# Softmax denominators moved from TensorE to a GpSimd add tree, group 1's first-norm refinement moved to VectorE, and the shared-expert to expert-block hand-over staggered by one quad

A Trainium2 kernel in raw Bass, reviewed for correctness before it was run.

## The reference

~~~python
import numpy as np
import jax
import jax.numpy as jnp
def _softmax(x, axis=-1):
    return jax.nn.softmax(x, axis=axis)
def _gelu(x):
    return jax.nn.gelu(x, approximate=True)
def _silu(x):
    return jax.nn.silu(x)
def _sigmoid(x):
    return jax.nn.sigmoid(x)
def _layernorm(x, axis=-1, eps=1e-05):
    m = jnp.mean(x, axis=axis, keepdims=True)
    v = jnp.var(x, axis=axis, keepdims=True)
    return (x - m) / jnp.sqrt(v + eps)
def _scatter_add(tgt, idx, src, axis=0):
    return tgt.at[idx].add(src)
def _segment_sum(src, seg, n):
    return jax.ops.segment_sum(src, seg, n)
kernel_name = 'mk_xattn_ffn_d1_seqx_r8_9951dc'
def setup_inputs(seed: int=0):
    np.random.seed(seed)
    _w = jnp.asarray
    def _rec_inputs():
        import jax
        import jax.numpy as jnp
        _rk = jax.random.key(seed)
        x = -0.000125 + 0.9999 * jax.random.normal(jax.random.fold_in(_rk, 1), (32, 64, 128), jnp.float32)
        _lenS = 64 - jax.random.randint(jax.random.fold_in(_rk, 7), (32,), 0, max(1, 64 // 4) + 1, jnp.int32)
        _lenS2 = 64 - jax.random.randint(jax.random.fold_in(_rk, 8), (32,), 0, max(1, 64 // 4) + 1, jnp.int32)
        _ctx_1024P = jax.random.normal(jax.random.fold_in(_rk, 11), (32, 16, 128), jnp.float32)
        _ctx_1024c = jax.random.dirichlet(jax.random.fold_in(_rk, 511), 0.3 * jnp.ones((16,), jnp.float32), (32, 64))
        _ctx_1024t = jnp.einsum('bsk,bkd->bsd', _ctx_1024c, _ctx_1024P)
        _ctx_1024t = _ctx_1024t * jax.lax.rsqrt(jnp.mean(jnp.square(_ctx_1024t)) + 1e-12) * 0.953939
        ctx_1024 = -1.52775e-05 + 0.999936 * (_ctx_1024t + 0.3 * jax.random.normal(jax.random.fold_in(_rk, 611), (32, 64, 128), jnp.float32))
        return (x, ctx_1024)
    x, ctx_1024 = _rec_inputs()
    def _L0_xattn_setup():
        import jax, jax.numpy as jnp
        import numpy as np
        D_MODEL = 128
        HEAD_SIZE = 128
        CONTEXT_SIZE = 128
        key = jax.random.key(seed)
        kq, kk, kv, kwq, kwk, kwv = jax.random.split(key, 6)
        B, S = (32, 128)
        scale = 1.0 / np.sqrt(D_MODEL)
        return {'query': jax.random.normal(kq, (B, S, D_MODEL), dtype=jnp.float32), 'key': jax.random.normal(kk, (B, S, D_MODEL), dtype=jnp.float32), 'value': jax.random.normal(kv, (B, S, D_MODEL), dtype=jnp.float32), 'w_q': jax.random.normal(kwq, (D_MODEL, HEAD_SIZE), dtype=jnp.float32) * scale, 'w_k': jax.random.normal(kwk, (D_MODEL, HEAD_SIZE), dtype=jnp.float32) * scale, 'w_v': jax.random.normal(kwv, (D_MODEL, HEAD_SIZE), dtype=jnp.float32) * scale, 'mask': 1}
    _L0_xattn_all = _L0_xattn_setup()
    _L0_xattn_in = {k: v for k, v in _L0_xattn_all.items() if k in ('w_q', 'w_k', 'w_v')}
    del _L0_xattn_all
    def _L0_ffn_setup():
        import jax, jax.numpy as jnp
        import numpy as np
        D_MODEL = 128
        N_EXPERTS = 8
        TOP_K = 2
        HIDDEN = 4 * D_MODEL
        key = jax.random.key(seed)
        ks = jax.random.split(key, 6)
        B, S = (2, 256)
        x = jax.random.normal(ks[0], (B, S, D_MODEL), dtype=jnp.float32)
        shared_w1 = jax.random.normal(ks[1], (HIDDEN, D_MODEL), dtype=jnp.float32) * 0.02
        shared_w2 = jax.random.normal(ks[2], (D_MODEL, HIDDEN), dtype=jnp.float32) * 0.02
        experts_w1 = jax.random.normal(ks[3], (N_EXPERTS, HIDDEN, D_MODEL), dtype=jnp.float32) * 0.02
        experts_w2 = jax.random.normal(ks[4], (N_EXPERTS, D_MODEL, HIDDEN), dtype=jnp.float32) * 0.02
        gate_w = jax.random.normal(ks[5], (N_EXPERTS, D_MODEL), dtype=jnp.float32) * 0.02
        return {'x': x, 'shared_w1': shared_w1, 'shared_w2': shared_w2, 'experts_w1': experts_w1, 'experts_w2': experts_w2, 'gate_w': gate_w}
    _L0_ffn_all = _L0_ffn_setup()
    _L0_ffn_in = {k: v for k, v in _L0_ffn_all.items() if k in ('shared_w1', 'shared_w2', 'experts_w1', 'experts_w2', 'gate_w')}
    del _L0_ffn_all
    return {'x': x, 'ctx_1024': ctx_1024, 'L0_xattn_w_q': _L0_xattn_in['w_q'], 'L0_xattn_w_k': _L0_xattn_in['w_k'], 'L0_xattn_w_v': _L0_xattn_in['w_v'], 'L0_ffn_shared_w1': _L0_ffn_in['shared_w1'], 'L0_ffn_shared_w2': _L0_ffn_in['shared_w2'], 'L0_ffn_experts_w1': _L0_ffn_in['experts_w1'], 'L0_ffn_experts_w2': _L0_ffn_in['experts_w2'], 'L0_ffn_gate_w': _L0_ffn_in['gate_w']}
def reference(x, ctx_1024, L0_xattn_w_q, L0_xattn_w_k, L0_xattn_w_v, L0_ffn_shared_w1, L0_ffn_shared_w2, L0_ffn_experts_w1, L0_ffn_experts_w2, L0_ffn_gate_w):
    import jax
    import jax.numpy as jnp
    def _L0_xattn_ref(query, key, value, w_q, w_k, w_v, mask):
        import jax, jax.numpy as jnp
        import numpy as np
        D_MODEL = 128
        HEAD_SIZE = 128
        CONTEXT_SIZE = 128
        q = jnp.einsum('bsd,dh->bsh', query, w_q)
        k = jnp.einsum('bsd,dh->bsh', key, w_k)
        v = jnp.einsum('bsd,dh->bsh', value, w_v)
        scale = 1.0 / np.sqrt(query.shape[-1]).astype(np.float32)
        scores = jnp.einsum('bqh,bkh->bqk', q, k) * scale
        if mask:
            S = scores.shape[1]
            causal = jnp.tril(jnp.ones((S, S), dtype=bool))
            scores = jnp.where(causal, scores, -jnp.inf)
        attn = jax.nn.softmax(scores, axis=-1)
        out = jnp.einsum('bqk,bkh->bqh', attn, v)
        return out
    def _L0_ffn_ref(x, shared_w1, shared_w2, experts_w1, experts_w2, gate_w):
        import jax, jax.numpy as jnp
        import numpy as np
        D_MODEL = 128
        N_EXPERTS = 8
        TOP_K = 2
        HIDDEN = 4 * D_MODEL
        B, S, D = x.shape
        T = B * S
        x_flat = x.reshape(T, D)
        shared = jnp.einsum('td,dh->th', x_flat, shared_w1.T)
        shared = jnp.einsum('th,hd->td', jax.nn.silu(shared), shared_w2.T)
        gate_logits = x_flat @ gate_w.T
        top_k_gates, top_k_idx = jax.lax.top_k(gate_logits, TOP_K)
        top_k_gates = jax.nn.softmax(top_k_gates, axis=1)
        gates = jnp.zeros((T, N_EXPERTS), dtype=x.dtype)
        gates = gates.at[jnp.arange(T)[:, None], top_k_idx].set(top_k_gates)
        h = jnp.einsum('td,ehd->teh', x_flat, experts_w1)
        expert_out = jnp.einsum('teh,edh->ted', jax.nn.silu(h), experts_w2)
        selected = jnp.einsum('ted,te->td', expert_out, gates)
        return (shared + selected).reshape(B, S, D)
    x = x + _L0_xattn_ref(_layernorm(x, axis=-1), ctx_1024, ctx_1024, L0_xattn_w_q, L0_xattn_w_k, L0_xattn_w_v, 1)
    x = x + _L0_ffn_ref(_layernorm(x, axis=-1), L0_ffn_shared_w1, L0_ffn_shared_w2, L0_ffn_experts_w1, L0_ffn_experts_w2, L0_ffn_gate_w)
    return x
_drawn_inputs = setup_inputs
def setup_inputs(seed=0):
    import zlib
    import numpy as np
    out = dict(_drawn_inputs(seed))
    spreads = {}
    factors = {}
    for name, (base, spread) in spreads.items():
        noise = np.random.default_rng([zlib.crc32(name.encode()), seed]).standard_normal(out[name].shape)
        drawn = base * np.exp(spread * noise) if base else spread * noise
        out[name] = jnp.asarray(drawn.astype(out[name].dtype))
    for name, factor in factors.items():
        out[name] = (out[name] * factor).astype(out[name].dtype)
    return out
~~~

## The kernel before

This version passed the check below.

Parts that the change does not touch are left out, as marked.

~~~python
from contextlib import ExitStack
import concourse.bass as bass
from concourse import mybir
P = 128
F32 = mybir.dt.float32
I32 = mybir.dt.int32
U32 = mybir.dt.uint32
BF16 = mybir.dt.bfloat16
ALU = mybir.AluOpType
ACT = mybir.ActivationFunctionType
AX_X = mybir.AxisListType.X
EPS = 1e-5
MASKED = -1.0e35
TAKEN = -3.0e38
RSQRT_MAGIC = float(0x5F3759DF)
ROW = 132
NOWHERE = 1 << 20
WARM_UPS = 6
IDENT_STEPS = 2
U = 3
def expert_blocks(tokens, experts):
    return 2 * tokens // P + experts - 1
def build(nc, x_rows, x_cols, ctx_cols, w_small, w1_cols, w2_cols, out_rows, routed, picked):
    _, TILES, D = x_rows.shape
    T = TILES * P
    NE = w1_cols.shape[1] - 1
    HID = w1_cols.shape[2]
    HC = HID // P
    S = 64
    GT = 8
    GROUPS = TILES // GT
    QT = 4
    QUADS = TILES // QT
    QW = QT * P
    QG = GT // QT
    SCALE = 1.0 / D ** 0.5
    REGION = T + P
    BLOCKS = expert_blocks(T, NE)
    SPARE = BLOCKS - 2 * T // P
    TURNS = BLOCKS // U
    assert BLOCKS == TURNS * U
    with ExitStack() as ctx:
        def sb(name, shape, dt=F32):
            return ctx.enter_context(nc.sbuf_tensor(name, shape, dt))
        def sem(name):
            return ctx.enter_context(nc.semaphore(name))
        x_sb = sb("x_sb", [P, TILES, D])
        xT_sb = sb("xT_sb", [P, T])
        cT_sb = sb("cT_sb", [P, T])
        w_sb = sb("w_sb", [P, w_small.shape[1]])
        wq_sb, wk_sb, wv_sb = (w_sb[:, k * D:(k + 1) * D] for k in range(3))
        gw_sb = w_sb[:, 3 * D:3 * D + NE]
        w1_sb = sb("w1_sb", [P, NE + 1, HID])
        w2_sb = sb("w2_sb", [P, NE + 1, HC, D])
        ident = sb("ident", [P, P])
        ident_b = sb("ident_b", [P, P], BF16)
        causal = sb("causal", [P, S], BF16)
        centre = sb("centre", [P, P])
        ones_f = sb("ones_f", [P, 1])
        ones_b = sb("ones_b", [P, P], BF16)
        before = sb("before", [P, P], BF16)
        rank_key = sb("rank_key", [P, GT, NE])
        region_start = sb("region_start", [P, GT, NE])
        block_no = sb("block_no", [1, BLOCKS])
        ones8 = sb("ones8", [1, NE])
        empty_row = sb("empty_row", [P, ROW])
        wq_c = sb("wq_c", [P, D])
        qk_w = sb("qk_w", [P, D])
        tT = sb("tT", [P, T])
        v_sb = sb("v_sb", [P, TILES, D])
        s_sb = sb("s_sb", [P, GROUPS, GT, S])
        s_max = sb("s_max", [P, GT])
        probs = sb("probs", [P, 2, GT, P])
        pT = sb("pT", [P, GT, P])
        rsum = sb("rsum", [P, GT])
        shift2 = sb("shift2", [P, TILES])
        stat = sb("stat", [P, TILES, 6])
        mv1 = sb("mv1", [P, TILES, 2])
        mv2 = sb("mv2", [P, TILES, 2])
        rstd1 = sb("rstd1", [P, TILES])
        rstd2 = sb("rstd2", [P, TILES])
        ve = sb("ve", [P, TILES])
        newton = sb("newton", [P, TILES])
        x2 = sb("x2", [P, TILES, D])
        sent = sb("sent", [P, TILES, 2, ROW])
        x2T = sb("x2T", [P, GT * P])
        x2nT = sb("x2nT", [P, T])
# ... lines 88 to 114 left out
        low_done = sb("low_done", [1, 1], I32)
        drained = sb("drained", [1, 1])
        dm = sb("dm", [P, TILES])
        dm2 = sb("dm2", [P, TILES, 2])
        e2 = sb("e2", [P, TILES, 2])
        e_sum = sb("e_sum", [P, TILES])
        gates = sb("gates", [P, TILES, 2])
        h_sb = sb("h_sb", [P, 2, HC, QW])
        acc = sb("acc", [P, TILES, D])
        xg = sb("xg", [P, U, ROW])
        xgT = sb("xgT", [P, U, P])
        w1_blk = sb("w1_blk", [P, U, HID])
        hT = sb("hT", [P, U, HID])
        y_sb = sb("y_sb", [P, U, D])
        goes_to = sb("goes_to", [P, BLOCKS], U32)
        y_in = [a[:].rearrange("p (i d) -> p i d", d=D) for a in (xT_sb, cT_sb)]
        banks = [ctx.enter_context(nc.psum_tensor(f"bank{i}", [P, 512], F32)) for i in range(8)]
        ps_t, ps_sums = (banks[0], banks[5]), banks[0]
        ps_s = (banks[1], banks[6])
        ps_pT = ps_x2nT = banks[2:4]
        ps_x2T = ((banks[1], banks[7]), banks[2:4])
        ps_o, ps_route = banks[4:6], banks[6]
        ps_v = (banks[7], banks[3], banks[0], banks[7])
        ps_up, ps_y = (banks[1], banks[7]), banks[4:6]
        ps_xg, ps_hT, ps_yb = banks[2], (banks[0], banks[3], banks[7]), banks[4:7]
        ld_w = sem("ld_w")
        ld_x = [sem(f"ld_x{i}") for i in range(QUADS)]
        ld_xT = [sem(f"ld_xT{i}") for i in range(QUADS)]
        ld_cT = [sem(f"ld_cT{i}") for i in range(QUADS)]
        ld_shared = sem("ld_shared")
        ld_experts = sem("ld_experts")
# ... lines 146 to 152 left out
        v_psum = sem("v_psum")
        v_sbuf = sem("v_sbuf")
        s_psum = sem("s_psum")
        s_read = sem("s_read")
        s_ready = sem("s_ready")
        exp_done = sem("exp_done")
        pT_psum = sem("pT_psum")
        pT_done = sem("pT_done")
        x2T_psum = sem("x2T_psum")
        x2T_done = sem("x2T_done")
        gw_psum = sem("gw_psum")
        gw_done = sem("gw_done")
        copied = sem("copied")
        x2nT_psum = sem("x2nT_psum")
        o_psum = sem("o_psum")
        sums_psum = sem("sums_psum")
        rsum_read = sem("rsum_read")
        x2_done = sem("x2_done")
        warm_data = sem("warm_data")
        guess1_done = sem("guess1_done")
        guess2_done = sem("guess2_done")
        norm1_known = sem("norm1_known")
        norm2_known = [sem(f"norm2_known{g}") for g in range(GROUPS)]
        x2n_done = sem("x2n_done")
        x2nT_done = sem("x2nT_done")
        l_psum = sem("l_psum")
        l_read = sem("l_read")
        chosen_done = sem("chosen_done")
        rank_psum = sem("rank_psum")
        rank_read = sem("rank_read")
        placed = sem("placed")
        sent_done = sem("sent_done")
        count_psum = sem("count_psum")
        tails_known = sem("tails_known")
# ... lines 187 to 208 left out
        def all_turns(eng, body, peeled=1):
# ... lines 210 to 215 left out
            for u in range(U):
                body((TURNS - 1) * U + u, TURNS - 1, u)
        def refine(E, link, dst, v, y):
            for _ in range(3):
                link(E.tensor_tensor(y, v, dst, ALU.mult))
# ... lines 221 to 229 left out
        def _(sp):
# ... lines 231 to 233 left out
            for g in range(GROUPS):
                quads = range(g * QG, (g + 1) * QG)
                for q in quads:
                    sp.dma_start(xT_sb[:, cols[q]], x_cols[:, cols[q]]).then_inc(ld_xT[q], 16)
                    sp.dma_start(x_sb[:, tiles[q], :], x_rows[:, tiles[q], :]).then_inc(ld_x[q], 16)
                for q in quads:
                    sp.dma_start(cT_sb[:, cols[q]], ctx_cols[:, cols[q]]).then_inc(ld_cT[q], 16)
# ... lines 241 to 267 left out
            for q in range(QUADS):
                sp.wait_ge(out_done, q + 1)
                sp.dma_start(out_rows[:, tiles[q], :], acc[:, tiles[q], :]).then_inc(stored, 16)
            sp.wait_ge(stored, 16 * QUADS)
        @block.gpsimd
        def _(pool):
            steps = [0]
            def link(ins):
                steps[0] += 1
                ins.then_inc(pool_step, 1)
                pool.wait_ge(pool_step, steps[0])
            G = nc.gpsimd
            link(G.memset(ident[:], 0.0))
            link(G.affine_select(out=ident[:], in_=ident[:], compare_op=ALU.not_equal, fill=1.0, base=0,
                                 pattern=[[-1, P]], channel_multiplier=1))
            link(G.memset(ident_b[:], 0.0))
            link(G.affine_select(out=ident_b[:], in_=ident_b[:], compare_op=ALU.not_equal, fill=1.0, base=0,
                                 pattern=[[-1, P]], channel_multiplier=1))
            link(G.memset(centre[:], -1.0 / D))
            link(G.affine_select(out=centre[:], in_=centre[:], compare_op=ALU.not_equal, fill=1.0 - 1.0 / D, base=0,
                                 pattern=[[-1, P]], channel_multiplier=1))
            link(G.memset(causal[:], 0.0))
            for b in range(2):
                rows = slice(b * S, (b + 1) * S)
                link(G.affine_select(out=causal[rows, :], in_=causal[rows, :], compare_op=ALU.is_ge,
                                     fill=MASKED, base=0, pattern=[[-1, S]], channel_multiplier=1))
            link(G.memset(ones_f[:], 1.0))
            G.memset(probs[:], 0.0).then_inc(consts_done, 1)
            pool.wait_ge(consts_done, 1)
            link(G.iota(rank_key[:], pattern=[[0, GT], [-1, NE]], base=NE, channel_multiplier=0,
                        allow_small_or_imprecise_dtypes=True))
            link(G.iota(region_start[:], pattern=[[0, GT], [REGION, NE]], base=0, channel_multiplier=0,
                        allow_small_or_imprecise_dtypes=True))
            link(G.iota(block_no[:], pattern=[[1, BLOCKS]], base=0, channel_multiplier=0,
                        allow_small_or_imprecise_dtypes=True))
            link(G.memset(ones8[:], 1.0))
            link(G.memset(ones_b[:], 1.0))
            link(G.affine_select(out=before[:], in_=ones_b[:], compare_op=ALU.is_gt, fill=0.0, base=0,
                                 pattern=[[1, P]], channel_multiplier=-1))
            link(G.memset(empty_row[:], 0.0))
            link(G.iota(empty_row[:, D:D + 1].bitcast(I32), pattern=[[0, 1]], base=NOWHERE, channel_multiplier=0))
            link(G.memset(sent[:, :, :, D + 1:ROW], 0.0))
            G.iota(sent[:, :, :, D].bitcast(I32), pattern=[[P, TILES], [T, 2]], base=0,
                   channel_multiplier=1).then_inc(route_consts, 1)
            tiles1, tiles2 = slice(GT, 2 * GT), slice(0, GT)
            pool.wait_ge(guess1_done, 1)
            refine(G, link, rstd1[:, tiles1], ve[:, tiles1], newton[:, tiles1])
            G.memset(drained[:], 0.0).then_inc(norm1_known, 1)
            pool.wait_ge(guess2_done, 1)
            refine(G, link, rstd2[:, tiles2], ve[:, tiles2], newton[:, tiles2])
            link(G.tensor_tensor(shift2[:, tiles2], mv2[:, tiles2, 0], rstd2[:, tiles2], ALU.mult))
            G.tensor_scalar(shift2[:, tiles2], shift2[:, tiles2], -1.0, None, ALU.mult).then_inc(norm2_known[0], 1)
            for g in range(GROUPS):
                pool.wait_ge(placed, g + 1)
                for k in range(2):
                    if k:
                        pool.wait_ge(copied, g + 1)
                    for i in range(g * GT, (g + 1) * GT):
                        if not k:
                            pool.wait_ge(x2n_done, i + 1)
                        G.indirect_dma_start(routed, bass.IndirectOffsetOnAxis(place[:, i, k:k + 1].bitcast(U32), 0),
                                             sent[:, i, k, :], None).then_inc(sent_done, 16)
            for b in range(BLOCKS):
                u = b % U
                pool.wait_ge(yb_ready, b + 1)
                G.indirect_dma_start(picked, bass.IndirectOffsetOnAxis(goes_to[:, b:b + 1], 0), y_sb[:, u, :], None,
                                     bounds_check=2 * T - 1, oob_is_err=False).then_inc(yb_sent[u], 16)
            for u in range(U):
                pool.wait_ge(yb_sent[u], 16 * TURNS)
            G.memset(drained[:], 1.0).then_inc(yb_ready, U)
        @block.tensor
        def _(pe):
            mm = nc.tensor.matmul
            pe.wait_ge(pool_step, IDENT_STEPS)
            for _ in range(WARM_UPS):
                mm(ps_v[0][:, 0:P], ident[:], ident[:], start=True, stop=True)
            pe.wait_ge(wq_centred, 1)
            mm(ps_o[0][:, 0:D], wq_c[:], wk_sb, start=True, stop=True).then_inc(qkw_psum, 1)
            def project_t(q):
                pe.wait_ge(ld_xT[q], 16)
                if q == 0:
                    pe.wait_ge(qkw_done, 1)
                if q >= 2:
                    pe.wait_ge(t_sbuf, q - 1)
                mm(ps_t[q % 2][:], qk_w[:], xT_sb[:, q * QW:(q + 1) * QW], start=True, stop=True).then_inc(t_psum, 1)
            def project_v(q):
                pe.wait_ge(ld_cT[q], 16)
                if q == 2:
                    pe.wait_ge(rsum_read, 1)
                elif q == 3:
                    pe.wait_ge(x2T_done, QG)
                for i in range(QT):
                    at = q * QW + i * P
                    last = mm(ps_v[q][:, i * D:(i + 1) * D], cT_sb[:, at:at + P], wv_sb, start=True, stop=True)
                last.then_inc(v_psum, 1)
            def score(g):
                pe.wait_ge(t_sbuf, QG * (g + 1))
                for q in range(QG * g, QG * (g + 1)):
                    pe.wait_ge(ld_cT[q], 16)
                mm(ps_s[g][:], ident_b[:], causal[:].unsqueeze(1).to_broadcast([P, GT, S]), start=True, stop=False)
                for i in range(GT):
                    for b in range(2):
                        at = (g * GT + i) * P + b * S
                        last = mm(ps_s[g][b * S:(b + 1) * S, i * S:(i + 1) * S], tT[:, at:at + S],
                                  cT_sb[:, at:at + S], start=False, stop=(i == GT - 1))
                last.then_inc(s_psum, 1)
            def transpose_probs(g):
                pe.wait_ge(exp_done, g + 1)
                pe.wait_ge(pT_done, QG * g) if g else pe.wait_ge(v_sbuf, 2)
                for q in range(QG):
                    for i in range(QT):
                        last = nc.tensor.transpose(ps_pT[q][:, i * P:(i + 1) * P], probs[:, g, q * QT + i, :], ident[:])
                    last.then_inc(pT_psum, 1)
            def attend(g):
                if g:
                    pe.wait_ge(v_sbuf, QUADS)
                else:
                    pe.wait_ge(t_sbuf, QUADS)
                for i in range(GT):
                    if i % QT == 0:
                        pe.wait_ge(pT_done, QG * g + i // QT + 1)
                    last = mm(ps_sums[:, i:i + 1], pT[:, i, :], ones_f[:], start=True, stop=True)
                last.then_inc(sums_psum, 1)
                if g:
                    rank(0)
                pe.wait_ge(v_sbuf, QG * (g + 1))
                if not g:
                    pe.wait_ge(gw_done, 1)
                for q in range(QG):
                    if g:
                        pe.wait_ge(x2_done, QG * (g - 1) + q + 1)
                    for i in range(q * QT, (q + 1) * QT):
                        last = mm(ps_o[q][:, (i % QT) * D:(i % QT + 1) * D], pT[:, i, :], v_sb[:, g * GT + i, :],
                                  start=True, stop=True)
                    last.then_inc(o_psum, 1)
            def transpose_x2(g):
                if g:
                    pe.wait_ge(x2nT_done, QG * g)
                else:
                    pe.wait_ge(s_read, 1)
                    pe.wait_ge(v_sbuf, 1)
                for q in range(QG):
                    pe.wait_ge(x2_done, QG * g + q + 1)
                    for i in range(QT):
                        last = nc.tensor.transpose(ps_x2T[g][q][:, i * P:(i + 1) * P], x2[:, g * GT + q * QT + i, :],
                                                   ident[:])
                    last.then_inc(x2T_psum, 1)
            def transpose_x2n(g):
                if g:
                    pe.wait_ge(x2T_done, QG * (g + 1))
                else:
                    pe.wait_ge(pT_done, QUADS)
                for q in range(QG):
                    pe.wait_ge(x2n_done, g * GT + (q + 1) * QT)
                    for i in range(QT):
                        last = nc.tensor.transpose(ps_x2nT[q][:, i * P:(i + 1) * P],
                                                   sent[:, g * GT + q * QT + i, 0, 0:D], ident[:])
                    last.then_inc(x2nT_psum, 1)
            def gate(g):
                if g:
                    pe.wait_ge(rank_read, g)
                else:
                    pe.wait_ge(s_read, GROUPS)
                for i in range(GT):
                    if i % QT == 0:
                        pe.wait_ge(x2T_done, QG * g + i // QT + 1)
                    last = mm(ps_route[:, i * NE:(i + 1) * NE], x2T[:, i * P:(i + 1) * P], gw_c[:],
                              start=True, stop=True)
                last.then_inc(l_psum, 1)
            def rank(g):
                pe.wait_ge(chosen_done, g + 1)
                at = GT * NE
# ... lines 440 to 446 left out
            def count():
                pe.wait_ge(rank_read, GROUPS)
                for t in range(TILES):
                    last = mm(ps_route[:, 0:NE], ones_b[:], chosen[:, t, :], start=(t == 0), stop=(t == TILES - 1))
                last.then_inc(count_psum, 1)
            def up(q, c0, c1):
                if q == 0 and c0 == 0:
                    pe.wait_ge(ld_shared, 32)
                    pe.wait_ge(x2T_done, QG)
                if c0 == 0:
                    pe.wait_ge(x2nT_done, q + 1)
                for c in range(c0, c1):
# ... lines 459 to 461 left out
                    mm(ps_up[n % 2][:], w1_sb[:, NE, c * P:(c + 1) * P], x2nT[:, q * QW:(q + 1) * QW],
                       start=True, stop=True).then_inc(h_psum, 1)
            def down(q):
                pe.wait_ge(h_sbuf, HC * (q + 1))
                if q >= 2:
                    pe.wait_ge(acc_done, q - 1)
                elif q == 0:
                    pe.wait_ge(x2_done, QUADS)
                for i in range(QT):
                    for c in range(HC):
# ... lines 472 to 477 left out
            pe.wait_ge(consts_done, 1)
            mm(ps_o[0][:, 0:NE], centre[:], gw_sb, start=True, stop=True).then_inc(gw_psum, 1)
            score(0)
            project_t(2)
# ... lines 482 to 503 left out
            for q in range(2, QUADS):
                up(q, 0, 2)
                down(q - 1)
                up(q, 2, HC)
            down(QUADS - 1)
            def turn_rows(b, turn, u):
                pe.wait_ge(ld_blk[u], 16 * (turn + 1))
                if not (isinstance(b, int) and b == 0):
                    pe.wait_ge(xgT_done, b)
                nc.tensor.transpose(ps_xg[:, 0:P], xg[:, u, 0:D], ident[:]).then_inc(xg_psum, 1)
            def block_up(b, u):
                pe.wait_ge(w1_ready, b + 1)
                for c in range(HC):
                    last = mm(ps_hT[u][:, c * P:(c + 1) * P], w1_blk[:, u, c * P:(c + 1) * P], xgT[:, u, :],
                              start=True, stop=True)
                last.then_inc(hT_psum, 1)
            def block_down(b, turn, u):
                e = pe.value_load(block_expert[0:1, bass.ds(b, 1)], min_val=0, max_val=NE)
                pe.wait_ge(hT_done, b + 1)
                if not (isinstance(turn, int) and turn == 0):
                    pe.wait_ge(yb_ready, b - U + 1)
                for c in range(HC):
                    last = mm(ps_yb[u][:, 0:D], hT[:, u, c * P:(c + 1) * P],
                              w2_sb[:, bass.ds(e, 1), c, :].rearrange("p a d -> p (a d)"),
                              start=(c == 0), stop=(c == HC - 1))
                last.then_inc(yb_psum, 1)
            pe.wait_ge(blocks_known, 1)
            pe.wait_ge(ld_experts, 32)
            pe.wait_ge(acc_done, QUADS)
            turn_rows(0, 0, 0)
            turn_rows(1, 0, 1)
            block_up(0, 0)
            def block(b, turn, u):
                last_turn = isinstance(b, int)
                if not last_turn or b + 2 < BLOCKS:
                    turn_rows(b + 2, turn + (u + 2) // U, (u + 2) % U)
                if not last_turn or b + 1 < BLOCKS:
                    block_up(b + 1, (u + 1) % U)
                block_down(b, turn, u)
            all_turns(pe, block)
        @block.scalar
        def _(act):
            A = nc.scalar.activation
            act.wait_ge(qkw_psum, 1)
            A(qk_w[:], ps_o[0][:, 0:D], ACT.Copy, scale=SCALE).then_inc(qkw_done, 1)
            def evacuate_t(q):
                act.wait_ge(t_psum, q + 1)
                A(tT[:, q * QW:(q + 1) * QW], ps_t[q % 2][:], ACT.Copy).then_inc(t_sbuf, 1)
            def evacuate_v(q):
                act.wait_ge(v_psum, q + 1)
                A(v_sb[:, q * QT:(q + 1) * QT, :], ps_v[q][:].rearrange("p (i d) -> p i d", i=QT),
                  ACT.Copy).then_inc(v_sbuf, 1)
            def softmax_exp(g):
                act.wait_ge(s_ready, g + 1)
                for b in range(2):
                    rows = slice(b * S, (b + 1) * S)
                    last = A(probs[rows, g, :, b * S:(b + 1) * S], s_sb[rows, g, :, :], ACT.Exp)
                last.then_inc(exp_done, 1)
            def evacuate_pT(g):
                for q in range(QG):
                    act.wait_ge(pT_psum, QG * g + q + 1)
                    if g and q == 0:
                        act.wait_ge(o_psum, QG * g)
                    A(pT[:, q * QT:(q + 1) * QT, :], ps_pT[q][:].rearrange("p (i q) -> p i q", i=QT),
                      ACT.Copy).then_inc(pT_done, 1)
            def evacuate_x2T(g):
                for q in range(QG):
                    act.wait_ge(x2T_psum, QG * g + q + 1)
                    if g and q == 0:
                        act.wait_ge(l_psum, g)
# ... lines 574 to 619 left out
            all_turns(act, block_hidden)
            act.wait_ge(dm_done, GROUPS)
            A(e2[:], dm2[:], ACT.Exp).then_inc(e2_done, 1)
            for u in range(U):
# ... lines 624 to 629 left out
        def _(dve):
            steps = [0]
            def link(ins):
                steps[0] += 1
                ins.then_inc(dve_step, 1)
                dve.wait_ge(dve_step, steps[0])
            V = nc.vector
            def guess(dst, var, v):
                link(V.tensor_scalar(v, var, EPS, None, ALU.add))
                link(V.tensor_scalar(dst.bitcast(I32), v.bitcast(I32), 1, None, ALU.logical_shift_right))
                return V.tensor_scalar(dst.bitcast(I32), dst.bitcast(I32), -1.0, RSQRT_MAGIC, ALU.mult, ALU.add)
            def rsqrt(dst, var, y, v):
                link(guess(dst, var, v))
                refine(V, link, dst, v, y)
            def statistics(src, mv, tiles):
                for i in tiles:
                    last = V.bn_stats(stat[:, i, :], src[:, i, :])
                link(last)
                for i in tiles:
                    last = V.bn_aggr(mv[:, i, :], stat[:, i, :])
                link(last)
            def norm1(g):
                tiles = slice(g * GT, (g + 1) * GT)
                for q in range(QG * g, QG * (g + 1)):
                    dve.wait_ge(ld_x[q], 16)
                    statistics(x_sb, mv1, range(q * QT, (q + 1) * QT))
                if g:
                    guess(rstd1[:, tiles], mv1[:, tiles, 1], ve[:, tiles]).then_inc(guess1_done, 1)
                else:
                    rsqrt(rstd1[:, tiles], mv1[:, tiles, 1], newton[:, tiles], ve[:, tiles])
            def softmax(g):
                dve.wait_ge(s_psum, g + 1)
                scores = ps_s[g][:].rearrange("p (i s) -> p i s", s=S)
                link(V.reduce_max(s_max[:], scores, AX_X))
                V.tensor_tensor(s_sb[:, g, :, :], scores, s_max[:].unsqueeze(2).to_broadcast([P, GT, S]),
                                ALU.subtract).then_inc(s_read, 1)
                dve.wait_ge(s_read, g + 1)
                if g:
                    dve.wait_ge(norm1_known, 1)
                V.tensor_tensor(s_sb[:, g, :, :], s_sb[:, g, :, :],
                                rstd1[:, g * GT:(g + 1) * GT].unsqueeze(2).to_broadcast([P, GT, S]),
                                ALU.mult).then_inc(s_ready, 1)
            def residual(g):
                dve.wait_ge(sums_psum, g + 1)
                V.reciprocal(rsum[:], ps_sums[:, 0:GT]).then_inc(rsum_read, 1)
                dve.wait_ge(rsum_read, g + 1)
                for q in range(QG):
                    dve.wait_ge(o_psum, QG * g + q + 1)
                    for i in range(q * QT, (q + 1) * QT):
                        last = V.scalar_tensor_tensor(x2[:, g * GT + i, :], ps_o[q][:, (i % QT) * D:(i % QT + 1) * D],
                                                      rsum[:, i:i + 1], x_sb[:, g * GT + i, :], ALU.mult, ALU.add)
                    last.then_inc(x2_done, 1)
            def statistics2(g):
                dve.wait_ge(x2_done, QG * (g + 1))
                statistics(x2, mv2, range(g * GT, (g + 1) * GT))
            def norm2(g):
                tiles = slice(g * GT, (g + 1) * GT)
                if g == 0:
                    guess(rstd2[:, tiles], mv2[:, tiles, 1], ve[:, tiles]).then_inc(guess2_done, 1)
                    return
                rsqrt(rstd2[:, tiles], mv2[:, tiles, 1], newton[:, tiles], ve[:, tiles])
                V.scalar_tensor_tensor(shift2[:, tiles], mv2[:, tiles, 0], -1.0, rstd2[:, tiles], ALU.mult,
                                       ALU.mult).then_inc(norm2_known[g], 1)
# ... lines 693 to 699 left out
            def choose(g):
                tiles = slice(g * GT, (g + 1) * GT)
                dve.wait_ge(l_psum, g + 1)
                V.tensor_copy(logits[:], ps_route[:, 0:GT * NE].rearrange("p (i e) -> p i e", e=NE)).then_inc(l_read, 1)
                dve.wait_ge(l_read, g + 1)
                link(V.reduce_max(m1[:], logits[:], AX_X))
                mark(first[:], logits, m1[:], key1[:])
                link(V.scalar_tensor_tensor(rest[:], first[:], TAKEN, logits[:], ALU.mult, ALU.add))
                link(V.reduce_max(m2[:], rest[:], AX_X))
                mark(second[:], rest, m2[:], key2[:])
                V.tensor_tensor(chosen[:, tiles, :], first[:], second[:], ALU.add).then_inc(chosen_done, 1)
                V.tensor_tensor(dm[:, tiles], m2[:], m1[:], ALU.subtract)
                link(V.tensor_tensor(best_is_low[:, tiles], key1[:], key2[:], ALU.is_gt))
            def gate_exponents(g):
                tiles = slice(g * GT, (g + 1) * GT)
                link(V.tensor_tensor(dm[:, tiles], dm[:, tiles], rstd2[:, tiles], ALU.mult))
                link(V.tensor_tensor(dm2[:, tiles, 1], dm[:, tiles], best_is_low[:, tiles], ALU.mult))
                V.tensor_tensor(dm2[:, tiles, 0], dm[:, tiles], dm2[:, tiles, 1], ALU.subtract).then_inc(dm_done, 1)
            def assign(g):
                dve.wait_ge(rank_psum, g + 1)
                ranks = ps_route[:, GT * NE:2 * GT * NE].rearrange("p (i e) -> p i e", e=NE)
                V.tensor_tensor(rest[:], ranks, region_start[:], ALU.add).then_inc(rank_read, 1)
                dve.wait_ge(rank_read, g + 1)
                link(V.tensor_tensor(tmp[:], chosen[:, g * GT:(g + 1) * GT, :], rest[:], ALU.mult))
                V.reduce_max(place_f[:, :, 1], tmp[:], AX_X)
# ... lines 725 to 727 left out
            def weigh():
                dve.wait_ge(e2_done, 1)
                link(V.tensor_tensor(e_sum[:], e2[:, :, 0], e2[:, :, 1], ALU.add))
                link(V.reciprocal(e_sum[:], e_sum[:]))
                link(V.tensor_tensor(gates[:], e2[:], e_sum[:].unsqueeze(2).to_broadcast([P, TILES, 2]), ALU.mult))
            def add_results(k, q):
                dve.wait_ge(ld_y[k][q], 16)
                for i in range(q * QT, (q + 1) * QT):
                    last = V.scalar_tensor_tensor(acc[:, i, :], y_in[k][:, i, :], gates[:, i, k:k + 1], acc[:, i, :],
                                                  ALU.mult, ALU.add)
                return last
            def copy_rows(g):
                tiles = slice(g * GT, (g + 1) * GT)
                dve.wait_ge(x2n_done, GT * (g + 1))
                V.tensor_copy(sent[:, tiles, 1, 0:D], sent[:, tiles, 0, 0:D]).then_inc(copied, 1)
            def plan_blocks():
                dve.wait_ge(count_psum, 1)
                counts = ps_route[0:1, 0:NE]
                link(V.tensor_scalar(count_i[:], counts, float(P - 1), None, ALU.add))
                V.tensor_tensor(tail_row[:], counts, region_start[0:1, 0, :], ALU.add).then_inc(tails_known, 1)
                link(V.tensor_scalar(nblk_i[:], count_i[:], P.bit_length() - 1, None, ALU.logical_shift_right))
                link(V.tensor_copy(nblk[:], nblk_i[:]))
# ... lines 750 to 758 left out
                V.scalar_tensor_tensor(block_row[:], block_no[:], float(P), row_f[:], ALU.mult,
                                       ALU.add).then_inc(blocks_known, 1)
            def add_shared(q):
                dve.wait_ge(y_psum, q + 1)
                tiles = slice(q * QT, (q + 1) * QT)
                V.tensor_tensor(acc[:, tiles, :], ps_y[q % 2][:].rearrange("p (i d) -> p i d", i=QT), x2[:, tiles, :],
                                ALU.add).then_inc(acc_done, 1)
            dve.wait_ge(ld_w, 16)
            statistics(wq_sb.unsqueeze(1), mv1, range(1))
            V.tensor_scalar(wq_c[:], wq_sb, mv1[:, 0, 0:1], None, ALU.subtract).then_inc(wq_centred, 1)
            dve.wait_ge(wq_centred, 1)
            norm1(0)
            softmax(0)
# ... lines 772 to 775 left out
            norm2(0)
            dve.wait_ge(route_consts, 1)
            choose(0)
            assign(0)
            residual(1)
            copy_rows(0)
            statistics2(1)
            norm2(1)
            choose(1)
            assign(1)
            add_shared(0)
            plan_blocks()
            copy_rows(1)
            dve.wait_ge(norm2_known[0], 1)
            gate_exponents(0)
            gate_exponents(1)
            add_shared(1); add_shared(2); add_shared(3)
            dve.wait_ge(blocks_known, 1)
            dve.wait_ge(ld_experts, 32)
            def expert_of(b):
                return V.value_load(block_expert[0:1, bass.ds(b, 1)], min_val=0, max_val=NE)
            def stage(b, u, e):
                dve.wait_ge(xg_psum, b + 1)
                V.tensor_copy(xgT[:, u, :], ps_xg[:, 0:P]).then_inc(xgT_done, 1)
                V.tensor_copy(w1_blk[:, u, :], w1_sb[:, bass.ds(e, 1), :].rearrange("p a h -> p (a h)"))
                V.tensor_copy(goes_to[:, bass.ds(b, 1)], xg[:, u, D:D + 1].bitcast(U32)).then_inc(w1_ready, 1)
            def result(b, turn, u):
                dve.wait_ge(yb_psum, b + 1)
                if not (isinstance(turn, int) and turn == 0):
                    dve.wait_ge(yb_sent[u], 16 * turn)
                V.tensor_copy(y_sb[:, u, :], ps_yb[u][:, 0:D]).then_inc(yb_ready, 1)
            stage(0, 0, expert_of(0))
            stage(1, 1, expert_of(1))
            def block(b, turn, u):
                more = not isinstance(b, int) or b + 2 < BLOCKS
                if more:
                    e = expert_of(b + 2)
                if not isinstance(b, int) or b > 0:
                    result(b - 1, turn if u else turn - 1, (u - 1) % U)
                if more:
                    stage(b + 2, (u + 2) % U, e)
            all_turns(dve, block, peeled=2)
            result(BLOCKS - 1, TURNS - 1, U - 1)
            weigh()
            for q in range(QUADS):
                last = add_results(0, q)
            link(last)
            for q in range(QUADS):
                add_results(1, q).then_inc(out_done, 1)
def kernel(x, ctx_1024, L0_xattn_w_q, L0_xattn_w_k, L0_xattn_w_v, L0_ffn_shared_w1, L0_ffn_shared_w2,
# ... lines 826 to 829 left out
    B, S, D = x.shape
    tiles = B * S // P
    HID = L0_ffn_shared_w1.shape[0]
    NE = L0_ffn_gate_w.shape[0]
# ... lines 834 to 846 left out
    for name, a in laid_out.items():
        arrays[name] = np.ascontiguousarray(a)
        args.append(nc.dram_tensor(name, a.shape, mybir.dt.from_np(a.dtype), kind="ExternalInput").ap())
    args.append(nc.dram_tensor("out_rows", (P, tiles, D), F32, kind="ExternalOutput").ap())
    spare = expert_blocks(B * S, NE) - 2 * B * S // P
    args.append(nc.dram_tensor("routed", (NE * (B * S + P) + spare * P, ROW), F32, kind="Internal").ap())
    args.append(nc.dram_tensor("picked", (2 * B * S, D), F32, kind="Internal").ap())
# ... lines 854 to 857 left out
~~~

## The change

The change takes the softmax row sums off TensorE and its PSUM bank. GpSimd now folds the 64 exponentials of each query row by halving adds as soon as `exp_done` rises, and VectorE takes the reciprocal of `sums`. VectorE refines the first norm's reciprocal root for both groups itself, which frees GpSimd for the sums. TensorE may also start the expert blocks after three shared-expert quads have been added, with the fourth added after the first two block stages.

~~~diff
--- before.py
+++ after.py
@@ -55,9 +55,8 @@
         ident = sb("ident", [P, P])
         ident_b = sb("ident_b", [P, P], BF16)
         causal = sb("causal", [P, S], BF16)
         centre = sb("centre", [P, P])
-        ones_f = sb("ones_f", [P, 1])
         ones_b = sb("ones_b", [P, P], BF16)
         before = sb("before", [P, P], BF16)
         rank_key = sb("rank_key", [P, GT, NE])
         region_start = sb("region_start", [P, GT, NE])
@@ -71,8 +70,10 @@
         s_sb = sb("s_sb", [P, GROUPS, GT, S])
         s_max = sb("s_max", [P, GT])
         probs = sb("probs", [P, 2, GT, P])
         pT = sb("pT", [P, GT, P])
+        part = sb("part", [P, GT, S // 2])
+        sums = sb("sums", [P, GROUPS, GT])
         rsum = sb("rsum", [P, GT])
         shift2 = sb("shift2", [P, TILES])
         stat = sb("stat", [P, TILES, 6])
         mv1 = sb("mv1", [P, TILES, 2])
@@ -128,9 +129,9 @@
         y_sb = sb("y_sb", [P, U, D])
         goes_to = sb("goes_to", [P, BLOCKS], U32)
         y_in = [a[:].rearrange("p (i d) -> p i d", d=D) for a in (xT_sb, cT_sb)]
         banks = [ctx.enter_context(nc.psum_tensor(f"bank{i}", [P, 512], F32)) for i in range(8)]
-        ps_t, ps_sums = (banks[0], banks[5]), banks[0]
+        ps_t = (banks[0], banks[5])
         ps_s = (banks[1], banks[6])
         ps_pT = ps_x2nT = banks[2:4]
         ps_x2T = ((banks[1], banks[7]), banks[2:4])
         ps_o, ps_route = banks[4:6], banks[6]
@@ -164,15 +165,12 @@
         gw_done = sem("gw_done")
         copied = sem("copied")
         x2nT_psum = sem("x2nT_psum")
         o_psum = sem("o_psum")
-        sums_psum = sem("sums_psum")
-        rsum_read = sem("rsum_read")
+        sums_known = sem("sums_known")
         x2_done = sem("x2_done")
         warm_data = sem("warm_data")
-        guess1_done = sem("guess1_done")
         guess2_done = sem("guess2_done")
-        norm1_known = sem("norm1_known")
         norm2_known = [sem(f"norm2_known{g}") for g in range(GROUPS)]
         x2n_done = sem("x2n_done")
         x2nT_done = sem("x2nT_done")
         l_psum = sem("l_psum")
@@ -290,9 +288,8 @@
             for b in range(2):
                 rows = slice(b * S, (b + 1) * S)
                 link(G.affine_select(out=causal[rows, :], in_=causal[rows, :], compare_op=ALU.is_ge,
                                      fill=MASKED, base=0, pattern=[[-1, S]], channel_multiplier=1))
-            link(G.memset(ones_f[:], 1.0))
             G.memset(probs[:], 0.0).then_inc(consts_done, 1)
             pool.wait_ge(consts_done, 1)
             link(G.iota(rank_key[:], pattern=[[0, GT], [-1, NE]], base=NE, channel_multiplier=0,
                         allow_small_or_imprecise_dtypes=True))
@@ -308,12 +305,21 @@
             link(G.iota(empty_row[:, D:D + 1].bitcast(I32), pattern=[[0, 1]], base=NOWHERE, channel_multiplier=0))
             link(G.memset(sent[:, :, :, D + 1:ROW], 0.0))
             G.iota(sent[:, :, :, D].bitcast(I32), pattern=[[P, TILES], [T, 2]], base=0,
                    channel_multiplier=1).then_inc(route_consts, 1)
-            tiles1, tiles2 = slice(GT, 2 * GT), slice(0, GT)
-            pool.wait_ge(guess1_done, 1)
-            refine(G, link, rstd1[:, tiles1], ve[:, tiles1], newton[:, tiles1])
-            G.memset(drained[:], 0.0).then_inc(norm1_known, 1)
+            for g in range(GROUPS):
+                pool.wait_ge(exp_done, g + 1)
+                half = S // 2
+                for b in range(2):
+                    rows, at = slice(b * S, (b + 1) * S), b * S
+                    last = G.tensor_tensor(part[rows, :, 0:half], probs[rows, g, :, at:at + half],
+                                           probs[rows, g, :, at + half:at + S], ALU.add)
+                link(last)
+                while half > 2:
+                    half //= 2
+                    link(G.tensor_tensor(part[:, :, 0:half], part[:, :, 0:half], part[:, :, half:2 * half], ALU.add))
+                G.tensor_tensor(sums[:, g, :], part[:, :, 0], part[:, :, 1], ALU.add).then_inc(sums_known, 1)
+            tiles2 = slice(0, GT)
             pool.wait_ge(guess2_done, 1)
             refine(G, link, rstd2[:, tiles2], ve[:, tiles2], newton[:, tiles2])
             link(G.tensor_tensor(shift2[:, tiles2], mv2[:, tiles2, 0], rstd2[:, tiles2], ALU.mult))
             G.tensor_scalar(shift2[:, tiles2], shift2[:, tiles2], -1.0, None, ALU.mult).then_inc(norm2_known[0], 1)
@@ -352,9 +358,9 @@
                 mm(ps_t[q % 2][:], qk_w[:], xT_sb[:, q * QW:(q + 1) * QW], start=True, stop=True).then_inc(t_psum, 1)
             def project_v(q):
                 pe.wait_ge(ld_cT[q], 16)
                 if q == 2:
-                    pe.wait_ge(rsum_read, 1)
+                    pe.wait_ge(t_sbuf, QUADS)
                 elif q == 3:
                     pe.wait_ge(x2T_done, QG)
                 for i in range(QT):
                     at = q * QW + i * P
@@ -379,22 +385,16 @@
                         last = nc.tensor.transpose(ps_pT[q][:, i * P:(i + 1) * P], probs[:, g, q * QT + i, :], ident[:])
                     last.then_inc(pT_psum, 1)
             def attend(g):
                 if g:
-                    pe.wait_ge(v_sbuf, QUADS)
+                    rank(0)
                 else:
                     pe.wait_ge(t_sbuf, QUADS)
-                for i in range(GT):
-                    if i % QT == 0:
-                        pe.wait_ge(pT_done, QG * g + i // QT + 1)
-                    last = mm(ps_sums[:, i:i + 1], pT[:, i, :], ones_f[:], start=True, stop=True)
-                last.then_inc(sums_psum, 1)
-                if g:
-                    rank(0)
                 pe.wait_ge(v_sbuf, QG * (g + 1))
                 if not g:
                     pe.wait_ge(gw_done, 1)
                 for q in range(QG):
+                    pe.wait_ge(pT_done, QG * g + q + 1)
                     if g:
                         pe.wait_ge(x2_done, QG * (g - 1) + q + 1)
                     for i in range(q * QT, (q + 1) * QT):
                         last = mm(ps_o[q][:, (i % QT) * D:(i % QT + 1) * D], pT[:, i, :], v_sb[:, g * GT + i, :],
@@ -519,8 +519,10 @@
                 last.then_inc(hT_psum, 1)
             def block_down(b, turn, u):
                 e = pe.value_load(block_expert[0:1, bass.ds(b, 1)], min_val=0, max_val=NE)
                 pe.wait_ge(hT_done, b + 1)
+                if isinstance(b, int) and b == 1:
+                    pe.wait_ge(acc_done, QUADS)
                 if not (isinstance(turn, int) and turn == 0):
                     pe.wait_ge(yb_ready, b - U + 1)
                 for c in range(HC):
                     last = mm(ps_yb[u][:, 0:D], hT[:, u, c * P:(c + 1) * P],
@@ -528,9 +530,9 @@
                               start=(c == 0), stop=(c == HC - 1))
                 last.then_inc(yb_psum, 1)
             pe.wait_ge(blocks_known, 1)
             pe.wait_ge(ld_experts, 32)
-            pe.wait_ge(acc_done, QUADS)
+            pe.wait_ge(acc_done, QUADS - 1)
             turn_rows(0, 0, 0)
             turn_rows(1, 0, 1)
             block_up(0, 0)
             def block(b, turn, u):
@@ -652,28 +654,22 @@
                 tiles = slice(g * GT, (g + 1) * GT)
                 for q in range(QG * g, QG * (g + 1)):
                     dve.wait_ge(ld_x[q], 16)
                     statistics(x_sb, mv1, range(q * QT, (q + 1) * QT))
-                if g:
-                    guess(rstd1[:, tiles], mv1[:, tiles, 1], ve[:, tiles]).then_inc(guess1_done, 1)
-                else:
-                    rsqrt(rstd1[:, tiles], mv1[:, tiles, 1], newton[:, tiles], ve[:, tiles])
+                rsqrt(rstd1[:, tiles], mv1[:, tiles, 1], newton[:, tiles], ve[:, tiles])
             def softmax(g):
                 dve.wait_ge(s_psum, g + 1)
                 scores = ps_s[g][:].rearrange("p (i s) -> p i s", s=S)
                 link(V.reduce_max(s_max[:], scores, AX_X))
                 V.tensor_tensor(s_sb[:, g, :, :], scores, s_max[:].unsqueeze(2).to_broadcast([P, GT, S]),
                                 ALU.subtract).then_inc(s_read, 1)
                 dve.wait_ge(s_read, g + 1)
-                if g:
-                    dve.wait_ge(norm1_known, 1)
                 V.tensor_tensor(s_sb[:, g, :, :], s_sb[:, g, :, :],
                                 rstd1[:, g * GT:(g + 1) * GT].unsqueeze(2).to_broadcast([P, GT, S]),
                                 ALU.mult).then_inc(s_ready, 1)
             def residual(g):
-                dve.wait_ge(sums_psum, g + 1)
-                V.reciprocal(rsum[:], ps_sums[:, 0:GT]).then_inc(rsum_read, 1)
-                dve.wait_ge(rsum_read, g + 1)
+                dve.wait_ge(sums_known, g + 1)
+                link(V.reciprocal(rsum[:], sums[:, g, :]))
                 for q in range(QG):
                     dve.wait_ge(o_psum, QG * g + q + 1)
                     for i in range(q * QT, (q + 1) * QT):
                         last = V.scalar_tensor_tensor(x2[:, g * GT + i, :], ps_o[q][:, (i % QT) * D:(i % QT + 1) * D],
@@ -788,9 +784,10 @@
             copy_rows(1)
             dve.wait_ge(norm2_known[0], 1)
             gate_exponents(0)
             gate_exponents(1)
-            add_shared(1); add_shared(2); add_shared(3)
+            add_shared(1)
+            add_shared(2)
             dve.wait_ge(blocks_known, 1)
             dve.wait_ge(ld_experts, 32)
             def expert_of(b):
                 return V.value_load(block_expert[0:1, bass.ds(b, 1)], min_val=0, max_val=NE)
@@ -805,8 +802,9 @@
                     dve.wait_ge(yb_sent[u], 16 * turn)
                 V.tensor_copy(y_sb[:, u, :], ps_yb[u][:, 0:D]).then_inc(yb_ready, 1)
             stage(0, 0, expert_of(0))
             stage(1, 1, expert_of(1))
+            add_shared(3)
             def block(b, turn, u):
                 more = not isinstance(b, int) or b + 2 < BLOCKS
                 if more:
                     e = expert_of(b + 2)
~~~

## The check

The check is the build for the chip, then a run in the instruction-level simulator with its race detector on. The run must end, and the outputs must be finite and agree with the reference within bounds. The ways it can end:

A. it passes
B. a data race: two accesses to the same memory (SBUF, PSUM or DRAM) that nothing orders, a PSUM bank conflict among them
C. a semaphore race: a wait that different increments can meet, or an increment or clear that is not ordered with a wait and can change what the wait sees
D. deadlock or hang: instructions wait on each other for ever, whether the build finds the cycle, the simulator stops, or the run times out
E. NaN or inf turns up in an output or on the way
F. wrong values: finite, but they differ from the reference by more than the check allows
G. a read of memory that was never written or still holds another tile's data, or an access out of bounds
H. the build refuses the kernel: no space, an operand or instruction that the hardware rules do not allow, or a check of the builder such as low-precision accumulation
I. the chip stops the program with an error

## The review, before the run

**Add tree.** `part` is [P, 8, 32]. The two first adds cover partitions 0–63 and 64–127, each from its own diagonal block `probs[rows, g, :, at:at + half]`, so every element of `part` is written before it is read. `half` goes 32, 16, 8, 4, 2, and the last add takes columns 0 and 1, so 64 terms become one. Each in-place step is linked. The sum runs over keys per query partition, as the ones matmul did over `pT`. Only fp32 summation order changes.

**Order around `probs`, `sums` and `rsum`.**
- ACT writes `probs` and raises `exp_done` on its second activation; GpSimd waits for `g + 1`.
- `sums[:, g, :]` is separate per group, and VectorE waits `sums_known, g + 1`.
- The reciprocal is linked before `rsum` is used as a scalar. The reuse of `rsum` for group 1 follows `statistics2(0)`, which waits on `x2_done`.

**`part` across groups.** This place deserves the least trust. Group 0's final add reads `part` and raises `sums_known`, but GpSimd does not wait on it before group 1's first add overwrites `part`. `pool.wait_ge(exp_done, g + 1)` covers this only if VectorE runs `softmax(1)` after `residual(0)`, and that part of the call order is not shown. What remains is a write after a read on one engine. It is per partition, and the Trainium skill's GPSIMD page says each core keeps its own 16 partitions and starts the next instruction after finishing its share of the last. The data is therefore safe; a detector strict about same-engine write-after-read could still object.

The unlinked `b == 0` add is covered by the link on `b == 1`, if GpSimd completes in order. The kernel relies on the same rule on VectorE in `statistics`.

**Bank 0.** `ps_sums` is gone. `project_v(2)` writes bank 0 after `t_sbuf, QUADS`, so both `ps_t[0]` evacuations are over. `attend(1)` still waits `v_sbuf` for 4 before its output matmuls, and `ps_hT[0]` comes later still.

**`pT` and banks 4 and 5.** The `pT_done` wait removed with the sums loop is restored as `QG * g + q + 1`, giving 1, 2, 3, 4. The `t_sbuf`, `gw_done` and `x2_done` waits still protect banks 4 and 5. ACT reuses `pT` only after `o_psum` reaches 2.

**Norm 1.** `rsqrt(...)` passes `newton` and `ve` slices for tiles 8–15 and links every step, so `softmax(1)` needs no cross-engine wait. GpSimd's remaining refinement uses tiles 0–7 after `guess2_done`.

**Staggered tail.** `acc_done` has one in-order incrementer.
- A value of 3 means `add_shared(2)` has read bank 4, so `block_down(0)` may write `ps_yb[0]`.
- Bank 5 is still read by `add_shared(3)`; `block_down(1)` waits for 4 first. Block 1 should lie in the peeled turn, where `b` is a Python int.
- Before that, TensorE touches banks 2, 0, 3 and 7. Bank 7 is free because `down(3)` waited for all of `h_sbuf`. Bank 6 is covered by `blocks_known`.
- The later read of `acc` in `add_results` is ordered by block 1's wait, then `yb_psum`, then VectorE's wait in `result(1)`.

**Deadlock.** `add_shared(3)` needs `y_psum` 4. `down(3)` raises it after needing only `acc_done` 2, before TensorE enters the blocks. Stages 0 and 1 need only `xg_psum` 1 and 2, and `turn_rows` needs `xgT_done` from those stages, so no cycle forms. GpSimd now waits for `exp_done` 2 before refining norm 2. This needs ACT to issue `softmax_exp(1)` before the group-0 normalisation. TensorE's wait `pT_done, QUADS` in `transpose_x2n(0)` fits that order without proving it, since the ACT call list is not shown.

**Build.** `part` and `sums` add about 1.1 KiB per partition to roughly 180 KiB. All operands of the new GpSimd adds are SBUF fp32. `IDENT_STEPS` counts only the first two links, which are unchanged. The visible uses of the removed names are all edited.

Chances: A 0.70, B 0.15, C 0.02, D 0.05, E 0.01, F 0.03, G 0.01, H 0.02, I 0.01.

Forecast: A

## The result

The version failed with a data race.

~~~text
RaceCondition: Serialization hazard (Pool instruction with Q7 core 4 writing SBUF partitions 64-79 then Pool instruction with Q7 core 0 writing SBUF partitions 64-79): the earlier instruction is Pool instruction #25 and engine Pool is only synchronized with Pool instructions through #24 when the current instruction issues; two Q7 cores both reading, or both writing, the same 16 SBUF partitions at the same time can corrupt data and hang the Pool engine (seen on trn2 hardware). Make the Pool engine wait for the earlier instruction's completion before it issues the current one.
Earlier instruction:
I-427 :  PL Iota wait:S[pool_step]>=18 out=[dt.int32@sent_set+128:[[4224, 128], [132, 32]]] pattern=[[128, 16], [2048, 2]] base=0 channel_multiplier=1  update:S[route_consts]++1
Current instruction:
I-430 :  PL TensorTensor out=[dt.float32@part_set+16384:[[256, 64], [1, 256]]] in=[dt.float32@probs_set+131136:[[2048, 64], [128, 8], [1, 32]], dt.float32@probs_set+131168:[[2048, 64], [128, 8], [1, 32]]] op=AluOpType.add  update:S[pool_step]++1
~~~

## The repair

A later version passed the same check. Against the failing version:

~~~diff
--- before.py
+++ after.py
@@ -65,19 +65,19 @@
         empty_row = sb("empty_row", [P, ROW])
         wq_c = sb("wq_c", [P, D])
         qk_w = sb("qk_w", [P, D])
         tT = sb("tT", [P, T])
         v_sb = sb("v_sb", [P, TILES, D])
         s_sb = sb("s_sb", [P, GROUPS, GT, S])
         s_max = sb("s_max", [P, GT])
         probs = sb("probs", [P, 2, GT, P])
         pT = sb("pT", [P, GT, P])
-        part = sb("part", [P, GT, S // 2])
+        part = sb("part", [P, GT, S])
         sums = sb("sums", [P, GROUPS, GT])
         rsum = sb("rsum", [P, GT])
         shift2 = sb("shift2", [P, TILES])
         stat = sb("stat", [P, TILES, 6])
         mv1 = sb("mv1", [P, TILES, 2])
         mv2 = sb("mv2", [P, TILES, 2])
         rstd1 = sb("rstd1", [P, TILES])
         rstd2 = sb("rstd2", [P, TILES])
         ve = sb("ve", [P, TILES])
@@ -300,30 +300,28 @@
             link(G.memset(ones8[:], 1.0))
             link(G.memset(ones_b[:], 1.0))
             link(G.affine_select(out=before[:], in_=ones_b[:], compare_op=ALU.is_gt, fill=0.0, base=0,
                                  pattern=[[1, P]], channel_multiplier=-1))
             link(G.memset(empty_row[:], 0.0))
             link(G.iota(empty_row[:, D:D + 1].bitcast(I32), pattern=[[0, 1]], base=NOWHERE, channel_multiplier=0))
             link(G.memset(sent[:, :, :, D + 1:ROW], 0.0))
             G.iota(sent[:, :, :, D].bitcast(I32), pattern=[[P, TILES], [T, 2]], base=0,
                    channel_multiplier=1).then_inc(route_consts, 1)
+            pool.wait_ge(route_consts, 1)
             for g in range(GROUPS):
                 pool.wait_ge(exp_done, g + 1)
-                half = S // 2
-                for b in range(2):
-                    rows, at = slice(b * S, (b + 1) * S), b * S
-                    last = G.tensor_tensor(part[rows, :, 0:half], probs[rows, g, :, at:at + half],
-                                           probs[rows, g, :, at + half:at + S], ALU.add)
-                link(last)
+                half = S
+                link(G.tensor_tensor(part[:], probs[:, g, :, 0:S], probs[:, g, :, S:P], ALU.add))
                 while half > 2:
                     half //= 2
                     link(G.tensor_tensor(part[:, :, 0:half], part[:, :, 0:half], part[:, :, half:2 * half], ALU.add))
                 G.tensor_tensor(sums[:, g, :], part[:, :, 0], part[:, :, 1], ALU.add).then_inc(sums_known, 1)
+                pool.wait_ge(sums_known, g + 1)
             tiles2 = slice(0, GT)
             pool.wait_ge(guess2_done, 1)
             refine(G, link, rstd2[:, tiles2], ve[:, tiles2], newton[:, tiles2])
             link(G.tensor_tensor(shift2[:, tiles2], mv2[:, tiles2, 0], rstd2[:, tiles2], ALU.mult))
             G.tensor_scalar(shift2[:, tiles2], shift2[:, tiles2], -1.0, None, ALU.mult).then_inc(norm2_known[0], 1)
             for g in range(GROUPS):
                 pool.wait_ge(placed, g + 1)
                 for k in range(2):
                     if k:
~~~

## Which parts matter

Each of these was run through the same check:

- only the part of the repair at lines 74 to 74 (from `part = sb("part", [P, GT, S // 2])`) of the failing version: failed with a data race, as before
- only the part of the repair at lines 309 to 316 (from `for g in range(GROUPS):`) of the failing version: was refused by the build ("AssertionError: tensor_tensor free size mismatch: AP[0] has 256 elements per partition, AP[1] has 512 elements per partition /   line 849, in kernel: build(nc, *args) /   line 270, in build: @block.gpsimd")
- only the part of the repair at lines 321 to 321 (from `tiles2 = slice(0, GT)`) of the failing version: failed with a data race, as before
- the repair without its part at lines 74 to 74 (from `part = sb("part", [P, GT, S // 2])`) of the failing version: was refused by the build ("AssertionError: tensor_tensor free size mismatch: AP[0] has 256 elements per partition, AP[1] has 512 elements per partition /   line 850, in kernel: build(nc, *args) /   line 270, in build: @block.gpsimd")
- the repair without its part at lines 309 to 316 (from `for g in range(GROUPS):`) of the failing version: failed with a data race, as before
- the repair without its part at lines 321 to 321 (from `tiles2 = slice(0, GT)`) of the failing version: failed with a data race ("RaceCondition: Single-core race (core 0) / WRITE(part) without proper synchronization with prior op READ(part) which is Pool instruction #32, but this WRITE is only synchronized with Pool instructions through #31. / Prior Instruction I-442 :  PL TensorTensor wait:S[pool_step]>=24 out=[dt.float32@sums_set:[[16, 128], [1, 8]]] in=[dt.float32@part_set:[[512, 128], [64, 8]], dt.float32@part_set+1:[[512, 128], [64, 8]]] op=AluOpType.add  update:S[sums_known]++1")

## Why

**The fault.** The last constant on GpSimd is this instruction:

`G.iota(sent[:, :, :, D].bitcast(I32), pattern=[[P, TILES], [T, 2]], base=0, channel_multiplier=1).then_inc(route_consts, 1)`

It is not wrapped in `link`, and GpSimd itself never waits for `route_consts`. The change puts the sum tree right behind it, with only `pool.wait_ge(exp_done, g + 1)` between them. The message shows that this wait does not carry the iota: Pool is synchronised through instruction #24, and the iota is #25.

The current instruction can be located from its addresses, counted in elements.
- `part` has 8 × 32 = 256 elements per partition, so `part_set+16384` is partition 64.
- `probs` has 2 × 8 × 128 = 2048 per partition. 64 × 2048 + 64 = 131136, which is partition 64, group 0, column 64; 131168 lies 32 columns further.

So this is the `g` = 0, `b` = 1 add, with `rows` = 64 to 127.

The iota covers 128 partitions from partition 0, so core 4 writes partitions 64–79. The `b` = 1 add starts at partition 64, and the message gives core 0 the writes to 64–79. Cores are evidently assigned from an instruction's start partition. Core 0 may be done with its iota share and with the `b` = 0 add while core 4 is still in the iota. Two cores then write the same 16 partitions. The bytes differ (`sent` against `part`); the hazard is over partitions and cores.

The earlier version left the same iota unwaited. What followed it there was `refine(G, link, rstd1[:, tiles1], ...)`, whose operands span all partitions and so keep each core on its own.

**A second race behind it.** The add that raises `sums_known` is not waited for by GpSimd either, and group 1's first add overwrites `part`. The repair without its part at line 321 fails on exactly this. The prior reader is the final add of `g` = 0: it writes `sums` at offset 0 and waits for `pool_step` 24, which is 18 + 1 + 5 links. The same unwaited final add and reuse stand in the failing version, where the first race is reported earlier.

**The repair.**
- Lines 309 to 316 add `pool.wait_ge(route_consts, 1)` and replace the two half-partition adds by one over all partitions. The repair without them fails as before, so they remove the first race. The two edits were not run apart. By the message's own advice the wait orders the pair; the full-width add also removes the shifted core assignment.
- The full-width add keeps the values. `G.memset(probs[:], 0.0)` zeroed the off-diagonal blocks, so adding columns 0:64 to 64:128 adds zeros.
- Line 74 only gives `part` the 64 columns this add needs. Without it the build refuses 256 against 512 elements. Alone it changes nothing.
- Line 321's hunk adds `pool.wait_ge(sums_known, g + 1)`. It removes the second race and is needed as well; alone it still fails as before.

The two waits order the pairs that were unordered, so this is a cure and not a silencing.

**Not settled.** Keeping the split adds and inserting only the two waits may be enough (not run). Whether the unlinked `b` = 0 add would have drawn its own complaint is not shown. The norm-1 move stays in the repair, but it had a share in the fault: it took away the full-width `refine` that stood between the iota and any later Pool work. The `project_v` and `attend` waits and the staggered `add_shared(3)` are unchanged by the repair, and neither message names them.

## On a chip

Yes, it could do harm: the tool message says that two cores writing the same 16 partitions can corrupt data and hang the Pool engine, as seen on trn2 hardware. The Trainium skill's GPSIMD page supports one half of the mechanism, that consecutive Pool instructions are no barrier between the Q7 cores; that core 0 serves partitions 64–79 of an instruction starting at partition 64 comes from the message alone. Whether the iota would really still be running when `exp_done` arrives is not shown.

## The review in hindsight

The forecast was A with B at 0.15. The review never compared the new Pool instructions with the unwaited one in front of them. The printed code shows the gap: the iota increments `route_consts`, nothing on GpSimd waits for it, and the next Pool instructions are adds on `rows`, whose second half starts at partition 64.

It did point at `part` across groups as the place of least trust, then closed it with "each core keeps its own 16 partitions and starts the next instruction after finishing its share of the last. The data is therefore safe". That applied the ownership rule to an instruction starting at partition 64 without checking that cores are counted from partition 0 there; the message shows they are not. The remark that a strict detector "could still object" was correct, as the repair without its part at line 321 shows, but the forecast gave a data race no more than 0.15.

The missing wait needed no hidden line: the final add carries `.then_inc(sums_known, 1)` without `link`, and the loop returns to write `part`. Whether `exp_done` covered it did depend on lines left out.

The reading of the sum's arithmetic, the bank moves and the staggered tail met no contradiction in the repaired version, which keeps the bank moves and the tail.

## What to carry to other kernels

When new work is inserted into a GpSimd stream, compare each of its instructions with every earlier one that GpSimd has not yet waited for, even where they touch different tensors (here the first new add matched the iota's start partition and the second did not): if they start at different partitions, different Q7 cores can work on the same 16 partitions. An increment on a semaphore that only other engines wait for does not by itself order GpSimd with itself. In a loop that reuses a scratch tile, also wait for the last reader before the next trip's first write; the check objected to the missing wait on one engine even when both instructions covered all partitions.
